# Filler matmuls on the tensor engine around the first transposes of the opening phase

A Trainium2 kernel in raw Bass, reviewed for correctness before it was run.

## The reference

~~~python
import numpy as np
import jax
import jax.numpy as jnp
def _softmax(x, axis=-1):
    return jax.nn.softmax(x, axis=axis)
def _gelu(x):
    return jax.nn.gelu(x, approximate=True)
def _silu(x):
    return jax.nn.silu(x)
def _sigmoid(x):
    return jax.nn.sigmoid(x)
def _layernorm(x, axis=-1, eps=1e-05):
    m = jnp.mean(x, axis=axis, keepdims=True)
    v = jnp.var(x, axis=axis, keepdims=True)
    return (x - m) / jnp.sqrt(v + eps)
def _scatter_add(tgt, idx, src, axis=0):
    return tgt.at[idx].add(src)
def _segment_sum(src, seg, n):
    return jax.ops.segment_sum(src, seg, n)
kernel_name = 'mk_macaron_d1_jaxref_r4_055775'
def setup_inputs(seed: int=0):
    np.random.seed(seed)
    _w = jnp.asarray
    def _L0_attn_setup():
        import jax, jax.numpy as jnp
        import numpy as np
        D_MODEL = 256
        D_STATE = 16
        D_CONV = 4
        EXPAND = 2
        D_INNER = D_MODEL * EXPAND
        B_SZ = 2
        SEQ = 1024
        key = jax.random.key(seed)
        ks = jax.random.split(key, 11)
        rn = lambda i, shape, scale=1.0: jax.random.normal(ks[i], shape, jnp.float32) * scale
        return {'x': rn(0, (B_SZ, SEQ, D_MODEL)), 'W_in': rn(1, (D_MODEL, D_INNER), D_MODEL ** (-0.5)), 'b_in': rn(2, (D_INNER,), 0.01), 'conv_w': rn(3, (D_INNER, 1, D_CONV), 0.1), 'conv_b': rn(4, (D_INNER,), 0.01), 'A': rn(5, (D_STATE, D_STATE), 0.1), 'Bp': rn(6, (D_STATE,)), 'Cp': rn(7, (D_STATE,)), 'Dp': rn(8, (1,)), 'W_out': rn(9, (D_INNER, D_MODEL), D_INNER ** (-0.5)), 'b_out': rn(10, (D_MODEL,), 0.01)}
    _L0_attn_in = _L0_attn_setup()
    def _L0_ffn_setup():
        import jax, jax.numpy as jnp
        import numpy as np
        B, S, H, F, E = (1, 512, 256, 512, 8)
        def _swiglu(x, wg, wu, wd):
            return jax.nn.silu(x @ wg.T) * (x @ wu.T) @ wd.T
        key = jax.random.key(seed)
        ks = jax.random.split(key, 8)
        sc = 1.0 / np.sqrt(H)
        scf = 1.0 / np.sqrt(F)
        return {'hidden_states': jax.random.normal(ks[0], (B, S, H), jnp.float32), 'gate_w': jax.random.normal(ks[1], (E, H), jnp.float32) * sc, 'shared_gate': jax.random.normal(ks[2], (F, H), jnp.float32) * sc, 'shared_up': jax.random.normal(ks[3], (F, H), jnp.float32) * sc, 'shared_down': jax.random.normal(ks[4], (H, F), jnp.float32) * scf, 'r_gate': jax.random.normal(ks[5], (E, F, H), jnp.float32) * sc, 'r_up': jax.random.normal(ks[6], (E, F, H), jnp.float32) * sc, 'r_down': jax.random.normal(ks[7], (E, H, F), jnp.float32) * scf}
    _L0_ffn_in = _L0_ffn_setup()
    _d = {'L0_attn_x': _L0_attn_in['x'], 'L0_attn_W_in': _L0_attn_in['W_in'], 'L0_attn_b_in': _L0_attn_in['b_in'], 'L0_attn_conv_w': _L0_attn_in['conv_w'], 'L0_attn_conv_b': _L0_attn_in['conv_b'], 'L0_attn_A': _L0_attn_in['A'], 'L0_attn_Bp': _L0_attn_in['Bp'], 'L0_attn_Cp': _L0_attn_in['Cp'], 'L0_attn_Dp': _L0_attn_in['Dp'], 'L0_attn_W_out': _L0_attn_in['W_out'], 'L0_attn_b_out': _L0_attn_in['b_out'], 'L0_ffn_gate_w': _L0_ffn_in['gate_w'], 'L0_ffn_shared_gate': _L0_ffn_in['shared_gate'], 'L0_ffn_shared_up': _L0_ffn_in['shared_up'], 'L0_ffn_shared_down': _L0_ffn_in['shared_down'], 'L0_ffn_r_gate': _L0_ffn_in['r_gate'], 'L0_ffn_r_up': _L0_ffn_in['r_up'], 'L0_ffn_r_down': _L0_ffn_in['r_down']}
    _x0 = _d['L0_attn_x']
    _d['L0_attn_x'] = jax.random.normal(jax.random.fold_in(jax.random.key(seed), 1), (2, 2048, 256), dtype=_x0.dtype)
    del _x0
    return _d
def reference(L0_attn_x, L0_attn_W_in, L0_attn_b_in, L0_attn_conv_w, L0_attn_conv_b, L0_attn_A, L0_attn_Bp, L0_attn_Cp, L0_attn_Dp, L0_attn_W_out, L0_attn_b_out, L0_ffn_gate_w, L0_ffn_shared_gate, L0_ffn_shared_up, L0_ffn_shared_down, L0_ffn_r_gate, L0_ffn_r_up, L0_ffn_r_down):
    def _L0_attn_ref(x, W_in, b_in, conv_w, conv_b, A, Bp, Cp, Dp, W_out, b_out):
        import jax, jax.numpy as jnp
        import numpy as np
        D_MODEL = 256
        D_STATE = 16
        D_CONV = 4
        EXPAND = 2
        D_INNER = D_MODEL * EXPAND
        B_SZ = 2
        SEQ = 1024
        Bsz, S, _ = x.shape
        d_inner = W_in.shape[1]
        u = x @ W_in + b_in
        u = u.transpose(0, 2, 1)
        u = jax.lax.conv_general_dilated(u, conv_w, window_strides=(1,), padding=[(D_CONV - 1, 0)], dimension_numbers=('NCH', 'OIH', 'NCH'), feature_group_count=d_inner) + conv_b[None, :, None]
        u = u.transpose(0, 2, 1)
        At = jnp.tanh(A)
        def step(h, u_t):
            h = jnp.einsum('ij,bdj->bdi', At, h) + u_t[..., None] * Bp
            y = jnp.einsum('j,bdj->bd', Cp, h) + Dp[0] * u_t
            return (h, y)
        h0 = jnp.zeros((Bsz, d_inner, Bp.shape[0]), x.dtype)
        _, ys = jax.lax.scan(step, h0, u.transpose(1, 0, 2))
        y = jax.nn.silu(ys.transpose(1, 0, 2))
        return y @ W_out + b_out
    def _L0_ffn_ref(hidden_states, gate_w, shared_gate, shared_up, shared_down, r_gate, r_up, r_down):
        import jax, jax.numpy as jnp
        import numpy as np
        B, S, H, F, E = (1, 512, 256, 512, 8)
        def _swiglu(x, wg, wu, wd):
            return jax.nn.silu(x @ wg.T) * (x @ wu.T) @ wd.T
        b, s, h = hidden_states.shape
        x = hidden_states.reshape(-1, h)
        shared_out = _swiglu(x, shared_gate, shared_up, shared_down)
        logits = x @ gate_w.T
        top_id = jnp.argmax(logits, axis=-1)
        score = jax.nn.sigmoid(jnp.max(logits, axis=-1))
        xs = x * score[:, None]
        def body(acc, ws):
            wg, wu, wd, e = ws
            xe = jnp.where((top_id == e)[:, None], xs, 0.0)
            return (acc + _swiglu(xe, wg, wu, wd), None)
        acc0 = jnp.zeros_like(x)
        routed_out, _ = jax.lax.scan(body, acc0, (r_gate, r_up, r_down, jnp.arange(E)))
        return (shared_out + routed_out).reshape(b, s, h)
    x = L0_attn_x
    x = x + 0.5 * _L0_ffn_ref(_layernorm(x, axis=-1), L0_ffn_gate_w, L0_ffn_shared_gate, L0_ffn_shared_up, L0_ffn_shared_down, L0_ffn_r_gate, L0_ffn_r_up, L0_ffn_r_down)
    x = x + _L0_attn_ref(_layernorm(x, axis=-1), L0_attn_W_in, L0_attn_b_in, L0_attn_conv_w, L0_attn_conv_b, L0_attn_A, L0_attn_Bp, L0_attn_Cp, L0_attn_Dp, L0_attn_W_out, L0_attn_b_out)
    x = x + 0.5 * _L0_ffn_ref(_layernorm(x, axis=-1), L0_ffn_gate_w, L0_ffn_shared_gate, L0_ffn_shared_up, L0_ffn_shared_down, L0_ffn_r_gate, L0_ffn_r_up, L0_ffn_r_down)
    return x
_drawn_inputs = setup_inputs
def setup_inputs(seed=0):
    import zlib
    import numpy as np
    out = dict(_drawn_inputs(seed))
    spreads = {}
    factors = {'L0_attn_b_in': 5.005, 'L0_attn_b_out': 4.562}
    for name, (base, spread) in spreads.items():
        noise = np.random.default_rng([zlib.crc32(name.encode()), seed]).standard_normal(out[name].shape)
        drawn = base * np.exp(spread * noise) if base else spread * noise
        out[name] = jnp.asarray(drawn.astype(out[name].dtype))
    for name, factor in factors.items():
        out[name] = (out[name] * factor).astype(out[name].dtype)
    return out
~~~

## The kernel before

This version passed the check below.

Parts that the change does not touch are left out, as marked.

~~~python
from contextlib import ExitStack
import concourse.bass as bass
from concourse import mybir
F32 = mybir.dt.float32
F32R = mybir.dt.float32r
BF16 = mybir.dt.bfloat16
I32 = mybir.dt.int32
ALU = mybir.AluOpType
ACT = mybir.ActivationFunctionType
AX = mybir.AxisListType
P = 128
LN_EPS = 1e-5
def build(nc, x, w_routed, w_shared, gate_w, w_in, w_out, vecs, b_in, b_out, ssm_a, ssm_bc, ssm_d, out):
    T, H = x.shape
    E, _, W = w_routed.shape
    C = w_in.shape[2]
    N = ssm_a.shape[0]
    KB = H // P
    FB = W // (2 * KB * P + H)
    F = FB * P
    CB = C // P
    GT = 4
    GN = GT * P
    NT = T // P
    NG = NT // GT
    NB = 2
    GB = NG // NB
    NH = NG // 2
    NS = NT + E - 1
    RING = 3
    ROW_RING = 5
    assert NS % RING == 0 and W == 2 * KB * F + FB * H and GT == CB == FB
    UP0, DN0 = KB * F, 2 * KB * F
    ZERO_STORES = -(-NS // (2 * GT))
    CH = 2 * P
    NC = GB * GN // CH
    FH = KB * P
    RG = 32
    xt = x.rearrange("(t p) h -> p t h", p=P)
    ot = out.rearrange("(t p) h -> p t h", p=P)
    xs_dram = nc.dram_tensor("xs_sorted", (NS * P, H), F32, kind="Internal").ap()
    ys_dram = nc.dram_tensor("ys_sorted", (NS * P, H), F32, kind="Internal").ap()
    xt_dram = nc.dram_tensor("xT_kept", (NG * P, KB * GN), F32, kind="Internal").ap()
# ... lines 44 to 46 left out
    k_dram = nc.dram_tensor("k_padded", (1, P + CH), F32, kind="Internal")
    s_dram = nc.dram_tensor("step_response", (NC, CH), F32, kind="Internal")
    with ExitStack() as ctx:
        def sb(name, shape, dt, stack=ctx):
            return stack.enter_context(nc.sbuf_tensor(name, shape, dt))
        def sem(name):
            return ctx.enter_context(nc.semaphore(name))
# ... lines 54 to 68 left out
        ones = sb("ones", [P, P], BF16)
        ones_r = sb("ones_r", [P, P], F32R)
        gw_f = sb("gw_f", [P, KB, RG], F32)
        tt_hi = sb("tt_hi", [P, CH], F32R)
# ... lines 73 to 79 left out
        HH = sb("HH", [P, NB, FH], F32R)
# ... lines 81 to 113 left out
        PQ = sb("PQ", [N, 2, 2, N], F32)
        At = sb("At", [N, N], F32)
        VO = sb("VO", [N, 2, CH], F32)
        SS = sb("SS", [N, CH], F32)
        GS = sb("GS", [N, 1 + NC], F32)
        CP = sb("CP", [N, NC], F32)
        RS = sb("RS", [N, P], F32)
        QR = sb("QR", [N, P], F32)
        OQ = sb("OQ", [N, CH], F32)
        VR = sb("VR", [P, 2, P], F32)
        QF = sb("QF", [P, P], F32)
        ST = sb("ST", [NC, CH], F32)
        kpad = sb("kpad", [1, P + CH], F32)
        HV = sb("HV", [P, CH], F32)
# ... lines 128 to 163 left out
        def bank(name):
            return ctx.enter_context(nc.psum_tensor(name, [P, 512], F32))
        B = [bank(f"bank{i}") for i in range(8)]
        XT = B[0:2]
        LG = B[0]
        G2, U2, D2 = B[2:4], B[4:6], B[6:8]
        UB, ZB, OB, SB_ = B[2:4], B[4:6], B[6:8], B[1]
        PF = (B[0], G2[0])
        R1_LG = (D2[0],) * (FB + 1) + (G2[1], U2[1], G2[1])
        LAST_LG = D2[0]
        y_hi, y_lo = hT_hi, hT_lo
# ... lines 175 to 180 left out
        s_zid = sem("identity_cleared")
        s_const = sem("constants_made")
        s_setp = sem("power_products_done")
        s_setv = sem("power_columns_copied")
# ... lines 185 to 314 left out
        ORDER = ((0, 7, 1, 2, 4, 5, 6, 3), (6, 7, 0, 1, 2, 3, 4, 5))
# ... lines 316 to 327 left out
        KEPT = (ORDER[0][2:], tuple(n_of(g) for g in ORDER[1][2:]))
# ... lines 329 to 335 left out
        ON_ACT = (1, 3, 4, 5)
        ON_DVE = (0, 2, 6, 7)
# ... lines 338 to 342 left out
        LATE = half_groups(1, 1)
        ADDED = [{}, {3: (LATE[0],)}, {2: (LATE[1],), FB: (LATE[2],)}]
        GATHERED = (6, 7, LATE[0], 0, LATE[1], 1, LATE[2], 2)
        def added(g): return 1 + LATE.index(g)
        def live(n): return 0 <= n < NG
        def mm3(pe, o, a_hi, a_lo, b_hi, b_lo, start, stop):
            pe.matmul(o, a_hi, b_hi, start=start, stop=False, skip_group_check=True)
            pe.matmul(o, a_lo, b_hi, start=False, stop=False, skip_group_check=True)
            return pe.matmul(o, a_hi, b_lo, start=False, stop=stop, skip_group_check=True)
        @block.tensor
        def _(pe):
            def setup_ssm(step):
                if step == 0:
                    pe.wait_ge(s_seta, 1)
                kw = dict(skip_group_check=True)
                o = B[7]
                pe.wait_ge(s_setv, 1 + step)
# ... lines 360 to 373 left out
            def setup_response():
                pe.wait_ge(s_setv, 12)
                kw = dict(skip_group_check=True)
                pe.matmul(B[0][0:1, 0:CH], bc[:, 1:2], VO[:, 0, :], start=True, stop=True, **kw)
                pe.matmul(B[0][0:N, CH:2 * CH], At[:, :], VO[:, 1, :], start=False, stop=True, **kw)
# ... lines 379 to 382 left out
            def setup_rows():
                pe.wait_ge(s_rsv, 2)
                kw = dict(skip_group_check=True)
                for s in range(2):
                    pe.matmul(B[0][:, s * P:(s + 1) * P], anti[:, :], VR[:, 1 - s, :], start=(s == 0), stop=True, **kw)
# ... lines 388 to 390 left out
            def setup_toeplitz():
                pe.wait_ge(s_hank, 16)
                pe.wait_ge(s_flv, 2)
                pe.matmul(B[1][:, 0:CH], anti[:, :], HV[:, :], start=True, stop=True,
                          skip_group_check=True).then_inc(s_tzp, 1)
            def transposes(place, ready_sem, ready, cuts, copies, banks=XT):
                pe.wait_ge(ready_sem, ready)
# ... lines 398 to 406 left out
            def logits(f, bank=LG):
                pe.wait_ge(s_xf, 2 * f + 2)
                xTf = xTf_r1(f) if f < NG else xTf_r1(0)
                for kb in range(KB):
                    for r in range(P // RG):
                        rs = slice(r * RG, (r + 1) * RG)
                        tokens = xTf[:, kb, :].rearrange("p (t q) -> p t q", t=GT)[:, :, rs]
                        mm = pe.matmul(bank[rs, 0:P], gw_f[:, kb, :], tokens, start=(kb == 0), stop=(kb == KB - 1),
                                       skip_group_check=True, tile_position=(0, r * RG))
                mm.then_inc(s_lg, 1)
            def prefix(L, o):
                pe.wait_ge(s_oh, L + 1)
                pe.matmul(o[:, 0:NT * E], upper[:, :], oh[:, :, :].rearrange("p t e -> p (t e)"),
                          start=True, stop=True, skip_group_check=True)
                pe.matmul(o[:, NT * E:2 * NT * E], ones[:, :], oh[:, :, :].rearrange("p t e -> p e t"),
                          start=False, stop=True, skip_group_check=True).then_inc(s_pf, 1)
            def shared_gu(L, g, fb, between=None):
                n = c_s(L, g)
# ... lines 425 to 437 left out
            def shared_down(L, g, fb, tokens=range(GT)):
                n = c_s(L, g)
                pe.wait_ge(s_hl, 4 * n + fb + 1)
                for t in tokens:
                    ts = slice(t * P, (t + 1) * P)
                    cs = slice(DN0 + fb * H, DN0 + (fb + 1) * H)
                    mm = mm3(pe, D2[t // 2][:, (t % 2) * H:(t % 2 + 1) * H], hT_hi[:, fb, ts],
                             hT_lo[:, fb, ts], ws_hi[:, cs], ws_lo[:, cs],
                             start=(fb == 0 and t % 2 == 0), stop=(fb == FB - 1))
# ... lines 447 to 495 left out
            MXT, MG, MU, MHT, MY = B[0], B[2], B[3], B[4], B[6]
# ... lines 497 to 502 left out
            def m_gate_up(L, s, e, par):
                q = L * NS + s
                pe.wait_ge(s_wl, e + (L * E + 1))
                pe.wait_ge(s_mxl, q + 1)
                for o, c0, done in ((MG, 0, s_mg), (MU, UP0, s_mu)):
                    for kb in range(KB):
                        cs = par * W + (c0 + kb * F)
                        wh = wr_hi[:, :, :].rearrange("p a w -> p (a w)")[:, bass.ds(cs, F)]
                        wl = wr_lo[:, :, :].rearrange("p a w -> p (a w)")[:, bass.ds(cs, F)]
                        mm = mm3(pe, o[:, :], xT_hi[:, kb, 0:P], xT_lo[:, kb, 0:P], wh, wl,
                                 start=(kb == 0), stop=(kb == KB - 1))
                    mm.then_inc(done, 1)
            def m_down(L, s, par):
                q = L * NS + s
                pe.wait_ge(s_mhl, q + 1)
                for fb in range(FB):
                    cs = par * W + (DN0 + fb * H)
                    wh = wr_hi[:, :, :].rearrange("p a w -> p (a w)")[:, bass.ds(cs, H)]
                    wl = wr_lo[:, :, :].rearrange("p a w -> p (a w)")[:, bass.ds(cs, H)]
                    mm = mm3(pe, MY[:, 0:H], hT_hi[:, fb, 0:P], hT_lo[:, fb, 0:P], wh, wl,
                             start=(fb == 0), stop=(fb == FB - 1))
                mm.then_inc(s_slot, 1)
            def m_transpose_h(L, s):
                pe.wait_ge(s_mh, L * NS + s + 1)
                for fb in range(FB):
                    mm = pe.transpose(MHT[:, fb * P:(fb + 1) * P], hf[:, 0, fb * P:(fb + 1) * P],
                                      ident[:, :])
                mm.then_inc(s_mth, 1)
            def expert_of(s):
                e = pe.value_load(slot_e[0:1, bass.ds(s, 1)], min_val=0, max_val=E - 1)
                return e, e % 2
            def routed_steps(L, s0, use0, count):
                prev, now = expert_of(s0 - 1)[1], None
                for a in range(count):
                    s = s0 + a
                    m_transpose(L, s + 1, (a + 2) % RING, use0 + (a + 2) // RING)
                    m_down(L, s - 1, prev)
                    if now is None:
                        now = expert_of(s)[1]
                    following = expert_of(s + 1)
                    m_transpose_h(L, s)
                    m_gate_up(L, s + 1, *following)
                    prev, now = now, following[1]
                return prev, now
            def routed_slots(L):
                pe.wait_ge(s_tab, L + 1)
                pe.wait_ge(s_end, 1)
                m_gate_up(L, 0, *expert_of(0))
                m_transpose(L, 1, 1, 0)
                following = expert_of(1)
                m_transpose_h(L, 0)
                m_gate_up(L, 1, *following)
                each = 3 * RING
                loops = (NS - 2) // each
                done = each * loops
                pe.wait_ge(s_add, 2 * (L * NG + NH + 1))
                with pe.Fori(0, loops) as h:
                    routed_steps(L, each * h + 1, RING * h, each)
                prev, now = routed_steps(L, done + 1, done // RING, NS - 2 - done)
                m_down(L, NS - 2, prev)
                m_transpose_h(L, NS - 1)
                m_down(L, NS - 1, now)
            def w_in_sums():
                pe.wait_ge(s_wio, 48)
                pe.wait_ge(s_ye, NS)
                for kb in range(KB):
                    pe.matmul(B[7][:, :], f32(ones_r[:, :]), wio_raw[:, 0, kb * C:(kb + 1) * C],
                              start=(kb == 0), stop=False, skip_group_check=True)
                pe.matmul(B[7][:, :], neg1[:, :], bi_f[:, :], start=False, stop=True,
                          skip_group_check=True).then_inc(s_csum, 1)
            def mix_chunk(n, c, seen):
                b = n % NB
                pe.wait_ge(s_xnl, n + 1)
                if c == 0 and n > 0:
                    pe.wait_ge(s_zl, KB * n)
                for kb in range(KB):
                    for s in range(2):
                        fs = slice(kb * P, (kb + 1) * P)
                        cs = slice(c * CH + s * P, (c + 1) * CH)
                        mm3(pe, ZB[kb][:, cs], xh[:, 2 * c + s, fs], xl[:, 2 * c + s, fs],
                            tt_hi[:, 0:CH - s * P], tt_lo[:, 0:CH - s * P],
                            start=(c == 0 and s == 0), stop=False)
                if c == 1:
                    pe.wait_ge(s_hhl, 2 * n + 1)
                elif n > 1:
                    pe.wait_ge(s_hhl, 2 * n - 2)
                for kb in range(KB):
                    mm = pe.matmul(ZB[kb][:, c * CH:(c + 1) * CH], HH[:, b, kb * P:(kb + 1) * P], oo[:, :],
                                   start=False, stop=True, skip_group_check=True)
                    if c == 1:
                        mm.then_inc(s_zp, 1)
                if c == 0 and n > 0:
                    pe.wait_ge(s_hhl, 2 * n)
                if seen > 0:
                    pe.wait_ge(s_xf, 2 * f_ln3(seen - 1) + 2)
                so = SB_[:, 0:FH]
                for s in range(2):
                    pe.matmul(so, va[:, s, :], xh[:, 2 * c + s, :], start=(s == 0), stop=False,
                              skip_group_check=True)
                    pe.matmul(so, vb[:, s, :], xl[:, 2 * c + s, :], start=False, stop=False,
                              skip_group_check=True)
                pe.matmul(so, qq[:, :], HH[:, b, :], start=False, stop=True,
                          skip_group_check=True).then_inc(s_stp, 1)
            def w_in_part(n, cb):
                pe.wait_ge(s_zl, KB * (n + 1))
                q = 4 * n + cb
                if q >= 2:
                    pe.wait_ge(s_v, q - 1)
                cs = slice(cb * P, (cb + 1) * P)
                for kb in range(KB):
                    mm = mm3(pe, UB[cb % 2][:, :], win_hi[:, kb, cs], win_lo[:, kb, cs], xT_hi[:, kb, :],
                             xT_lo[:, kb, :], start=(kb == 0), stop=(kb == KB - 1))
                mm.then_inc(s_um, 1)
            def b_out_part(n):
                if n == 0:
                    pe.wait_ge(s_add, 2 * NG)
                else:
                    pe.wait_ge(s_x2, 2 * n)
                for t in range(GT):
                    pe.matmul(OB[t // 2][:, (t % 2) * H:(t % 2 + 1) * H], ones_r[:, :], bo_hl[:, :],
                              start=(t % 2 == 0), stop=False, skip_group_check=True)
            def w_out_part(n, cb):
                pe.wait_ge(s_yl, 4 * n + cb + 1)
                for t in range(GT):
                    ts = slice(t * P, (t + 1) * P)
                    mm = mm3(pe, OB[t // 2][:, (t % 2) * H:(t % 2 + 1) * H], y_hi[:, cb, ts], y_lo[:, cb, ts],
                             wout_hi[:, cb, :], wout_lo[:, cb, :], start=False, stop=(cb == CB - 1))
                    if cb == CB - 1 and t % 2 == 1:
                        mm.then_inc(s_o, 1)
                if cb < CB - 1:
                    mm.then_inc(s_oc, 1)
            def ln3_transposes(n, states, cuts=0):
                pe.wait_ge(s_hhl, states)
                if cuts == 0:
                    pe.wait_ge(s_lgc, f_ln3(n))
                transposes(1, s_xn3, n + 1, cuts, f_ln3(n))
            def attention():
                for n in range(NG + 1):
                    if live(n - 2):
                        w_out_part(n - 2, 1)
                        w_out_part(n - 2, 2)
                        w_out_part(n - 2, 3)
                    if live(n) and n > 0:
                        w_in_part(n, 0)
                        w_in_part(n, 1)
                    if live(n - 3):
                        ln3_transposes(n - 3, 2 * min(n + 1, NG))
                    if live(n - 1):
                        b_out_part(n - 1)
                    if live(n + 1):
                        mix_chunk(n + 1, 0, max(n - 2, 0))
                    if live(n - 1):
                        w_out_part(n - 1, 0)
                    if live(n):
                        w_in_part(n, 2)
                    if live(n + 1):
                        mix_chunk(n + 1, 1, max(n - 2, 0))
                    if live(n):
                        w_in_part(n, 3)
                    if live(n - 3) and n < NG:
                        logits(f_ln3(n - 3))
            def attention_end():
                g = ORDER[1][0]
                pe.wait_ge(s_v, 4 * NG)
                pe.wait_ge(s_zl, KB * NG)
                logits(f_ln3(NG - 3), U2[1])
                w_out_part(NG - 1, 1)
                w_out_part(NG - 1, 2)
                w_out_part(NG - 1, 3)
                shared_gu(1, g, 0)
                ln3_transposes(NG - 2, 2 * NG, c_s(1, g) + 1)
                pe.wait_ge(s_lgc, f_ln3(NG - 2))
                shared_gu(1, g, 1)
                pe.wait_ge(s_x2, 2 * NG)
                logits(f_ln3(NG - 2), D2[1])
                shared_gu(1, g, 2, lambda: ln3_transposes(NG - 1, 2 * NG, c_s(1, g) + 1))
                logits(f_ln3(NG - 1), LAST_LG)
                shared_gu(1, g, 3)
                pe.wait_ge(s_sg, 4 * c_s(1, g) + 3)
                prefix(1, PF[1])
                pe.wait_ge(s_lgc, 2 * NG)
                for fb in range(FB):
                    shared_down(1, g, fb)
            pe.sem_inc(s_slot, 1)
            def r1_transposes(g):
                ready_sem, ready = xn_ready(g)
                transposes(g % 2, ready_sem, ready, min(g, 1), f_r1(g))
            def r1_logits(g):
                if g == 0:
                    pe.wait_ge(s_late, 16 * 4)
                    pe.wait_ge(s_gwz, 1)
                if 1 <= g < FB + 1:
                    pe.wait_ge(s_lgc, g)
                elif g == FB + 1:
                    pe.wait_ge(s_sg, FB)
                elif g == FB + 2:
                    pe.wait_ge(s_h, FB)
                elif g == FB + 3:
                    pe.wait_ge(s_lgc, g - 1)
                logits(f_r1(g), R1_LG[g])
            setup_ssm(0)
            setup_ssm(1)
            pe.wait_ge(s_const, 2)
            r1_transposes(0)
            pe.wait_ge(s_wsl, 1)
            shared_gu(0, 0, 0)
            r1_logits(0)
            setup_ssm(2)
            r1_transposes(1)
            shared_gu(0, 0, 1)
            r1_logits(1)
            r1_transposes(2)
            setup_ssm(3)
            setup_ssm(4)
            r1_logits(2)
            setup_ssm(5)
            r1_transposes(3)
            pe.wait_ge(s_wsl, 2)
            shared_gu(0, 0, 2)
            r1_logits(3)
            setup_ssm(6)
            r1_transposes(4)
            shared_gu(0, 0, 3)
            r1_logits(4)
            r1_transposes(5)
            setup_ssm(7)
            setup_ssm(8)
            r1_logits(5)
            r1_transposes(6)
            setup_ssm(9)
            setup_ssm(10)
            r1_logits(6)
            r1_transposes(7)
            pe.wait_ge(s_wsl, 3)
            pe.wait_ge(s_setv, 12)
            pe.wait_ge(s_lgc, FB + 1)
            shared_down(0, 0, 0)
            r1_logits(7)
            shared_down(0, 0, 1)
            shared_down(0, 0, 2)
            shared_down(0, 0, 3)
            shared(0, 0)
            routed_slots(0)
            shared(0, 1)
            attention()
            attention_end()
            shared(1, 0)
            routed_slots(1)
            shared(1, 1)
        @block.scalar
        def _(act):
            def hi(o, i):
                return act.activation(o, i, ACT.Copy)
            def xt_hi(m):
                for kb in range(KB):
                    act.wait_ge(s_xt, 2 * m + kb + 1)
                    hi(xT_hi[:, kb, :], XT[kb][:, :]).then_inc(s_xh, 1)
            def xt_kept_hi(L, g):
                p = place_s(L, g)
                if g == half_groups(L, 1)[0]:
                    act.wait_ge(s_mu, (L + 1) * NS)
                else:
                    act.wait_ge(s_u, 4 * c_s(L, g))
                act.wait_ge(s_xg[p], loaded_s(L, g))
                for kb in range(KB):
                    hi(xT_hi[:, kb, :], kept_part(p, kb)).then_inc(s_xh, 1)
            def xt_copy(m, dst=xTf, banks=XT):
                for kb in range(KB):
                    act.wait_ge(s_xt, 2 * m + kb + 1)
                    act.activation(dst[:, kb, :], banks[kb][:, :], ACT.Copy).then_inc(s_xf, 1)
            def s_silu(L, g, fb):
                act.wait_ge(s_g, 4 * c_s(L, g) + fb + 1)
                act.activation(sg[:, fb % 2, :], G2[fb % 2][:, :], ACT.Silu).then_inc(s_sg, 1)
            def s_hi(L, g, fb):
                act.wait_ge(s_h, 4 * c_s(L, g) + fb + 1)
                hi(hT_hi[:, fb, :], hf[:, fb % 2, :]).then_inc(s_hh, 1)
            def shared_group(L, half, i):
                groups = half_groups(L, half)
                g = groups[i]
                s_silu(L, g, 0)
                if L == 0 and half == 0 and i == 0:
                    prefix_copy(L)
                for fb in range(1, FB):
                    s_silu(L, g, fb)
                    if L == 0 and half == 0 and fb == 2 and i == 1:
                        act.wait_ge(s_flp, 1)
                        hi(va[:, :, :].rearrange("p s m -> p (s m)"), B[0][:, 0:CH])
                        hi(vb[:, :, :].rearrange("p s m -> p (s m)"), B[0][:, 0:CH])
                        hi(oo[:, :], B[0][:, CH:2 * CH])
                        hi(qq[:, :], QF[:, :]).then_inc(s_fla, 1)
                    if L == 0 and half == 0 and fb == 2 and i == 3:
                        act.wait_ge(s_tzp, 1)
                        hi(tt_hi[:, :], B[1][:, 0:CH]).then_inc(s_tza, 1)
                    s_hi(L, g, fb - 1)
                s_hi(L, g, FB - 1)
                if g != groups[-1]:
                    xt_kept_hi(L, groups[i + 1])
            def prefix_copy(L):
                act.wait_ge(s_pf, L + 1)
                act.activation(pfx[:, :, :, :].rearrange("p a t e -> p (a t e)"), PF[L][:, :],
                               ACT.Copy).then_inc(s_pfc, 1)
            def scores(L):
                act.wait_ge(s_mx, L + 1)
                act.activation(score[:, :], mx[:, :], ACT.Sigmoid).then_inc(s_sc, 1)
            def shared(L, half):
                groups = half_groups(L, half)
                for i, g in enumerate(groups):
                    if L == 0 and half == 1 and g == groups[-1]:
                        ln2_apply(0)
                        ln2_hi(0)
                    shared_group(L, half, i)
                    if L == 0 and half == 1 and i == 0:
                        cut_w_io()
            MXT, MG, MHT, MY = B[0], B[2], B[4], B[6]
            def m_x_hi(L, s):
                act.wait_ge(s_mt, L * NS + s + 1)
                hi(xT_hi[:, :, 0:P], MXT[:, 0:KB * P].rearrange("p (k t) -> p k t", k=KB)).then_inc(s_mxh, 1)
            def m_y(L, s, j, use, fresh):
                act.wait_ge(s_slot, L * NS + s + 2)
                if not fresh:
                    act.wait_ge(s_yst[j], 16 * (L * (NS // RING) + use))
                act.activation(rows[:, GT + j, :], MY[:, 0:H], ACT.Copy, scale=0.5).then_inc(s_ye, 1)
            def routed_body(L, i, first=False, last=False):
                for j in range(RING):
                    s = i * RING + j
                    act.wait_ge(s_mg, L * NS + s + 1)
                    act.activation(sg[:, 0, :], MG[:, :], ACT.Silu).then_inc(s_msg, 1)
                    if not (last and j == RING - 1):
                        m_x_hi(L, s + 1)
                    if not (first and j == 0):
                        m_y(L, s - 1, (j - 1) % RING, i - (j == 0), L == 0 and first)
                    act.wait_ge(s_mth, L * NS + s + 1)
                    hi(hT_hi[:, :, 0:P], MHT[:, :].rearrange("p (f t) -> p f t", f=FB)).then_inc(s_mhh, 1)
                if last:
                    xt_kept_hi(L, half_groups(L, 1)[0])
                    m_y(L, i * RING + RING - 1, RING - 1, i, False)
            def routed_slots(L):
                m_x_hi(L, 0)
                routed_body(L, 0, first=True)
                with act.Fori(1, NS // RING - 1) as i:
                    routed_body(L, i)
                routed_body(L, NS // RING - 1, last=True)
            def ln2_apply(n):
                p, g = NG + n % 2, group_of(n)
                act.wait_ge(s_nb2, n + 1)
                if n > 0:
                    act.wait_ge(s_xnl, n)
                for t in range(GT):
                    ins = act.activation(xg[:, 0, t, :], acc[:, g * GT + t, :], ACT.Identity,
                                         bias=shift[:, p, t:t + 1], scale=rstd[:, p, t:t + 1])
                ins.then_inc(s_xa, 1)
            def ln2_hi(n):
                act.wait_ge(s_xa, n + 1)
                if n > 0:
                    act.wait_ge(s_stp, 2 * n)
                hi(xh[:, :, :], xg[:, 0, :, :]).then_inc(s_xnh, 1)
            def state_hi(n, c):
                act.wait_ge(s_stp, 2 * n + c + 1)
                hi(HH[:, n % NB, :], SB_[:, 0:FH]).then_inc(s_hhh, 1)
            def mix_hi(n):
                if n > 0:
                    act.wait_ge(s_um, 4 * n)
                for kb in range(KB):
                    act.wait_ge(s_zp, KB * n + kb + 1)
                    hi(xT_hi[:, kb, :], ZB[kb][:, :]).then_inc(s_zh, 1)
            def ln3_apply(n):
                p = g = group_of(n)
                act.wait_ge(s_nb3, n + 1)
                if n > 0:
                    act.wait_ge(s_xt, 2 * t_ln3(n))
                for t in range(GT):
                    ins = act.activation(xg[:, 1, t, :], acc[:, g * GT + t, :], ACT.Identity,
                                         bias=shift[:, p, t:t + 1], scale=rstd[:, p, t:t + 1])
                ins.then_inc(s_xn3, 1)
            def ln3_copy(n):
                if n - 1 in KEPT[1]:
                    act.wait_ge(s_xc[(n - 1) % 2], stored(1, n - 1))
                xt_copy(t_ln3(n))
            def first_tap(n, cb):
                q = 4 * n + cb
                act.wait_ge(s_um, q + 1)
                if n + 2 < NG:
                    if n >= 4:
                        act.wait_ge(s_hc, n - 3)
                    act.activation(halo[:, n % 4, cb, :], UB[cb % 2][:, GN - 3:GN], ACT.Copy)
                if n >= 2:
                    act.wait_ge(s_yl, q - 7)
                act.activation(v[:, n % 2, cb, :], UB[cb % 2][:, :], ACT.Copy,
                               scale=vec[:, cb, 3:4]).then_inc(s_tap3, 1)
            def y_silu(n, cb):
                act.wait_ge(s_vb, 4 * n + cb + 1)
                act.activation(v[:, n % 2, cb, :], v[:, n % 2, cb, :], ACT.Silu).then_inc(s_y, 1)
            def y_round(n, cb):
                act.wait_ge(s_y, 4 * n + cb + 1)
                if n > 0:
                    if cb < CB - 1:
                        act.wait_ge(s_oc, 3 * (n - 1) + cb + 1)
                    else:
                        act.wait_ge(s_o, 2 * n)
                hi(y_hi[:, cb, :], v[:, n % 2, cb, :]).then_inc(s_yh, 1)
            def attention():
                ln2_apply(1)
                state_hi(0, 0)
                state_hi(0, 1)
                mix_hi(0)
# ... lines 908 to 1034 left out
        def _(dve):
# ... lines 1036 to 1067 left out
            def ln3_stats(n):
                wait_apart(dve, s_x2, 2 * n + 2)
                norm_stats(n, group_of(n), 2 + n % 2, group_of(n), s_st3, s_mv3)
            def copy_logits(g, count, bank=LG):
                dve.wait_ge(s_lg, count)
                dve.transpose(tiles(lg, g).rearrange("p t e -> p (t e)"), bank[:, 0:P]).then_inc(s_lgc, 1)
            steps = [0]
# ... lines 1075 to 1078 left out
            def choose(L):
                def b3(ap):
                    return ap.unsqueeze(2).to_broadcast([P, NT, E])
                dve.wait_ge(s_lgc, (L + 1) * NG)
                dve.wait_ge(s_const, 11)
                dve.tensor_reduce(mx[:, :], lg[:, :, 0:E], AX.X, ALU.max).then_inc(s_mx, 1)
                dve.wait_ge(s_mx, L + 1)
# ... lines 1086 to 1137 left out
            def setup_b_out():
                dve.wait_ge(s_late, 16 * 4)
                dve.wait_ge(s_const, 10)
                dve.tensor_copy(bo_hl[0:1, :], bo_f[:, :]).then_inc(s_bo, 1)
                dve.wait_ge(s_bo, 1)
# ... lines 1143 to 1145 left out
            def add_shared(L, g, halves=(0, 1)):
                n = c_s(L, g)
                dve.wait_ge(s_scl, n + 1)
                for a in halves:
                    dve.wait_ge(s_d, 2 * n + a + 1)
                    half = acc[:, bass.ds(g * GT + 2 * a, 2), :]
                    dve.scalar_tensor_tensor(half, D2[a][:, :].rearrange("p (t h) -> p t h", t=2), 0.5, half,
                                             ALU.mult, ALU.add).then_inc(s_add, 1)
            def shared_group(L, half, i):
# ... lines 1155 to 1267 left out
            SCALED = ({}, {2: (5,), FB: (6,)}, {1: (7,)}, {})
            MXT, MU, MHT = B[0], B[3], B[4]
# ... lines 1270 to 1349 left out
            def attention_end():
# ... lines 1351 to 1365 left out
                s_mult(1, g, 1)
                copy_logits(group_of(n - 1), f_ln3(n - 1) + 1, D2[1])
                s_lo(1, g, 1)
                dve.wait_ge(s_hl, 4 * c_s(1, g) + 1)
# ... lines 1370 to 1391 left out
            def setup_start():
                dve.wait_ge(s_small, 16 * 2)
                dve.wait_ge(s_const, 1)
                dve.tensor_copy(VO[:, :, 0:1].squeeze(2), bc[:, :])
                dve.tensor_copy(SS[:, 0:1], bc[:, 0:1])
# ... lines 1397 to 1488 left out
        def _(pool):
# ... lines 1490 to 1653 left out
            def pstep(ins, n):
                ins.then_inc(s_const, 1)
                pool.wait_ge(s_const, n)
            pool.memset(mhalf[:, :], -0.5)
            pool.memset(ident[:, :], 0.0).then_inc(s_zid, 1)
# ... lines 1659 to 1664 left out
            pstep(pool.memset(zeros[:, :, :], 0.0), 4)
            pool.memset(f32(ones_r[:, :]), 1.0)
            pool.memset(neg1[:, :], -1.0)
            pool.memset(f32(bo_hl[:, :]), 0.0)
# ... lines 1669 to 1836 left out
def kernel(L0_attn_x, L0_attn_W_in, L0_attn_b_in, L0_attn_conv_w, L0_attn_conv_b, L0_attn_A, L0_attn_Bp,
# ... lines 1838 to 1849 left out
    A = np.asarray(L0_attn_A)
# ... lines 1851 to 1868 left out
    aps = {k: nc.dram_tensor(k, a.shape, mybir.dt.from_np(a.dtype), kind="ExternalInput").ap()
           for k, a in arrays.items()}
    out = nc.dram_tensor("out", (nb * s, h), F32, kind="ExternalOutput").ap()
# ... lines 1872 to 1875 left out
~~~

## The change

At the start of the kernel the tensor engine has little dense work while inputs and weights arrive, so its clock gate stays at half rate. The change adds `keep_clock`, which issues short runs of throwaway 128-column matmuls of `ones_r` with itself, 12 before the first transposes and 22 after them. The wait on `s_const` is raised from 2 to 5 so that `ones_r` has been filled before it is read. The products go to a corner of the down-projection bank `D2[1]`, which real work uses only later and starts afresh with `start=True`.

~~~diff
--- before.py
+++ after.py
@@ -699,12 +699,17 @@
                     pe.wait_ge(s_h, FB)
                 elif g == FB + 3:
                     pe.wait_ge(s_lgc, g - 1)
                 logits(f_r1(g), R1_LG[g])
+            def keep_clock(count):
+                for _ in range(count):
+                    pe.matmul(D2[1][:, 0:P], ones_r[:, :], ones_r[:, :], start=True, stop=True, skip_group_check=True)
             setup_ssm(0)
             setup_ssm(1)
-            pe.wait_ge(s_const, 2)
+            pe.wait_ge(s_const, 5)
+            keep_clock(12)
             r1_transposes(0)
+            keep_clock(22)
             pe.wait_ge(s_wsl, 1)
             shared_gu(0, 0, 0)
             r1_logits(0)
             setup_ssm(2)
~~~

## The check

The check is the build for the chip, then a run in the instruction-level simulator with its race detector on. The run must end, and the outputs must be finite and agree with the reference within bounds. The ways it can end:

A. it passes
B. a data race: two accesses to the same memory (SBUF, PSUM or DRAM) that nothing orders, a PSUM bank conflict among them
C. a semaphore race: a wait that different increments can meet, or an increment or clear that is not ordered with a wait and can change what the wait sees
D. deadlock or hang: instructions wait on each other for ever, whether the build finds the cycle, the simulator stops, or the run times out
E. NaN or inf turns up in an output or on the way
F. wrong values: finite, but they differ from the reference by more than the check allows
G. a read of memory that was never written or still holds another tile's data, or an access out of bounds
H. the build refuses the kernel: no space, an operand or instruction that the hardware rules do not allow, or a check of the builder such as low-precision accumulation
I. the chip stops the program with an error

## The review, before the run

**Purpose.** The Trainium skill's TensorE page says the array runs at half clock until about 3.4 µs of sustained activity. Filler matmuls are therefore a sensible idea. The questions are what they read, and where they write.

**Operand `ones_r`.** Pool fills it with `pool.memset(f32(ones_r[:, :]), 1.0)`, directly after `pstep(..., 4)`. The visible memsets that follow carry no increment, so the fifth increment of `s_const` comes from a later Pool instruction. `pe.wait_ge(s_const, 5)` therefore covers the fill, given Pool's in-order completion, which `mhalf` already relies on. Looks safe.

**Old condition.** 5 implies 2, so the identity needed by `r1_transposes(0)` is still covered. Nothing visible in the Pool start-up waits for PE, so no cycle appears.

**Legality.** The operands are 128×128 F32R and the output is 128 fp32 columns in one bank. `b_out_part` already uses `ones_r` as a stationary operand, and `mix_chunk` has moving operands 128 columns wide. `skip_group_check=True` is set. Safe.

**Destination bank.** `G2, U2, D2 = B[2:4], B[4:6], B[6:8]` makes `D2[1]` the same tensor as `B[7]`. `setup_ssm` contains `o = B[7]`, so the state-space power products live in that bank.

The protocol there is a ping-pong between PE and DVE:
- PE runs `pe.wait_ge(s_setv, 1 + step)`, multiplies into `B[7]`, and signals `s_setp` ("power_products_done").
- DVE copies the result out and raises `s_setv` ("power_columns_copied").
- The start contributes 1 and the eleven steps (0 to 10) contribute 11. This matches the `s_setv` value of 12 that `setup_response` waits for.

In numbers:
- `setup_ssm(0)` waits for 1.
- `setup_ssm(1)` waits for 2, meaning step 0 has been copied.
- The copy of step 1 is known to be done only at `s_setv >= 3`. That wait sits at the head of `setup_ssm(2)`.
- The new order is `setup_ssm(1)`, `pe.wait_ge(s_const, 5)`, `keep_clock(12)`, and only much later `setup_ssm(2)`.

The first twelve fillers therefore write `B[7][:, 0:128]` on all partitions with only `s_setv >= 2` known. DVE may not have started reading step 1's product. `s_const` is Pool's counter of constants and says nothing about DVE's copy.

`setup_ssm(0)` also waits for `s_seta`, so the `s_const` wait is probably already met and PE would go straight on. Program order on PE does not help, because the other party is DVE.

Column choice offers no escape. The Trainium skill's PSUM page says two engines in the same bank and quadrant collide even on disjoint columns. The fillers cover all four quadrants, including the one holding the 16-row results. If columns also overlap, the product there is replaced by 128.0 and later powers made from it are spoiled.

The kernel itself shows the required guard. Before the first real use of `D2[1]` under that name, `shared_down(0, 0, 0)`, PE executes `pe.wait_ge(s_setv, 12)`. `keep_clock` skips that ownership rule.

**Second run.** `keep_clock(22)` follows `r1_transposes(0)`, whose ready wait may or may not lie behind DVE's copy. This does not rescue the first run. The remaining setup steps follow on PE in order, so they are not themselves a hazard.

**Other banks.** The transposes use `B[0:2]`, the first gate and up products use `B[2:6]`, and the logits of group 0 use `D2[0]` = `B[6]`. The fillers touch none of them.

**Later contents of `D2[1]`.** `shared_down` begins each bank with `start=True`, so leftover 128.0 values there are harmless.

**Least trusted place.** The first `keep_clock(12)`, between `setup_ssm(1)` and DVE's copy out of `B[7]`. The hidden lines of `setup_ssm` could only close this by waiting for `s_setv >= 3` at the end of step 1, which the wait at its head makes unlikely.

Chances: A 5%, B 84%, C 1%, D 1%, E 2%, F 4%, G 1%, H 2%, I 0%.

Forecast: B

## The result

The version failed with a data race.

~~~text
PsumBankConflict: PSUM bank conflict (core 0): DVE READ(bank7) and the earlier PE WRITE(bank7) both use PSUM bank 7, partitions 0-31, and nothing orders them: the earlier instruction is PE instruction #52 and engine DVE is only synchronized with PE instructions through #30. Two engines may not access one 2048-byte PSUM bank within the same 32-partition quadrant at the same time, reads included and whether or not their bytes overlap (here partitions 0-127 on PE and 0-15 on DVE): the bank is one single-ported RAM per partition and the hardware does not arbitrate. On trn2 the NEFF runs to completion and NRT reports TRAINIUM_NC_ERROR_TYPE_PSUM_COLLISION (NRT_EXEC_COMPLETED_WITH_ERR, code 1004), a colliding read can return corrupted data and a colliding Activation or DVE write is mostly dropped; measured for every pairing of a PE write, an Activation read or write and a DVE read or write in one block, clean across quadrants and across banks. Order the two with a semaphore wait, or put them on different banks. (neuron-cc's scheduler fences such pairs, in a pass concourse does not run; Tile serializes the accesses to each PSUM bank.)
Prior Instruction I-109 :  PE Matmult out=[dt.float32@bank7_set:[[512, 128], [1, 128]]] in=[dt.float32r@ones_r_set:[[128, 128], [1, 128]], dt.float32r@ones_r_set:[[128, 128], [1, 128]]] start_tensor_calc=True stop_tensor_calc=True tile_size=(128, 128) tile_position=(0, 0) 
Current Instruction I-7461 : DVE TensorCopy wait:S[power_products_done]>=2 out=[dt.float32@VO_set+2:[[512, 16], [256, 2], [1, 2]]] in=[dt.float32@bank7_set:[[512, 16], [128, 2], [1, 2]]] 
~~~

## The repair

A later version passed the same check. Against the failing version:

~~~diff
--- before.py
+++ after.py
@@ -696,19 +696,19 @@
                 elif g == FB + 1:
                     pe.wait_ge(s_sg, FB)
                 elif g == FB + 2:
                     pe.wait_ge(s_h, FB)
                 elif g == FB + 3:
                     pe.wait_ge(s_lgc, g - 1)
                 logits(f_r1(g), R1_LG[g])
             def keep_clock(count):
                 for _ in range(count):
-                    pe.matmul(D2[1][:, 0:P], ones_r[:, :], ones_r[:, :], start=True, stop=True, skip_group_check=True)
+                    pe.matmul(D2[0][:, 0:P], ones_r[:, :], ones_r[:, :], start=True, stop=True, skip_group_check=True)
             setup_ssm(0)
             setup_ssm(1)
             pe.wait_ge(s_const, 5)
             keep_clock(12)
             r1_transposes(0)
             keep_clock(22)
             pe.wait_ge(s_wsl, 1)
             shared_gu(0, 0, 0)
             r1_logits(0)
~~~

## Why

**The fault.** `G2, U2, D2 = B[2:4], B[4:6], B[6:8]` makes `D2[1]` the same PSUM tensor as `B[7]`. At this point `B[7]` is in use, because `setup_ssm` has `o = B[7]` for the power products. The added line `pe.matmul(D2[1][:, 0:P], ones_r[:, :], ones_r[:, :], start=True, ...)` therefore writes a bank whose contents DVE still has to copy out.

**Order of events.**
1. PE runs `setup_ssm(0)` after `s_setv >= 1`, then `setup_ssm(1)` after `s_setv >= 2`, by `pe.wait_ge(s_setv, 1 + step)`.
2. The value 2 shows that step 0 was copied. The copy of step 1 is first known at 3, which PE waits for only at the head of `setup_ssm(2)`.
3. Before the change, the code between those two calls, as far as it is printed, stayed within banks 0 to 6 and left bank 7 alone. The change puts `keep_clock(12)` and `keep_clock(22)` there.
4. The one new wait, `pe.wait_ge(s_const, 5)`, counts Pool's constants. It orders the fill of `ones_r` before the fillers and orders nothing against DVE.

**The message.** The reader is a DVE TensorCopy with `wait:S[power_products_done]>=2` and output `VO_set+2`, two columns wide. `setup_start` fills `VO[:, :, 0:1]`. With doubling, step 0 then fills column 1 and step 1 fills columns 2 and 3, so this is step 1's copy.

Its wait orders DVE behind PE only "through #30". The filler is PE instruction #52, and by the message nothing makes PE wait for the copy before it; the wait at the head of `setup_ssm(2)` comes only after both filler runs.

The two accesses share more than a bank. The filler writes columns 0 to 127 on partitions 0-127. The copy reads columns 0-1 and 128-129 on partitions 0-15. Columns 0-1 overlap, and a product of 128 ones with 128 ones is 128.0, so a filler that lands first destroys half of what the copy fetches.

**The repair.** One token changes: `D2[1]` becomes `D2[0]`, which is `B[6]`.
- The printed code between kernel start and the fillers has no other user of bank 6.
- Its first real use is `logits(f_r1(0), R1_LG[0])`, with `R1_LG[0] = D2[0]`. PE issues it after both filler runs, so it follows them in PE program order.
- That call begins each row group with `start=(kb == 0)` and overwrites the same columns 0 to 127, so no 128.0 survives.
- As far as the code is printed, DVE first reads the bank in `copy_logits`, after `s_lg`, which the logits themselves raise.

This is a cure: the fillers and DVE no longer share a bank in that interval. The passing run confirms it. The `s_const` wait, the counts 12 and 22 and the operands stay as they were, so they had no part in the fault.

**Not settled.** The message does not say which filler #52 is. Nor is it shown whether the second run of fillers would race by itself, since `r1_transposes(0)` waits on a semaphore whose source is in lines left out. No run shows whether the fillers save time.

## On a chip

It can fail there, when the two accesses overlap in time. The Trainium skill's PSUM page measures a TensorE write against a VectorE read in one bank and quadrant as a `PSUM_COLLISION` (status 1004) that can return wrong data. By the code, even without a simultaneous access, a filler that lands before the copy replaces columns 0-1 with 128.0, which would spoil step 1's power columns. No chip run is shown.

## The review in hindsight

The review forecast B and named the right conflict, fillers against DVE's copy of step 1 in bank 7. Whether the reported filler #52 belongs to the first run, its least trusted place, is not shown. The deciding step was resolving the alias, "makes `D2[1]` the same tensor as `B[7]`", and then counting `s_setv`: 2 is known when `setup_ssm(1)` starts, while step 1's copy is known only at 3. It also saw that the added `s_const` wait belongs to Pool and says nothing about DVE.

It left the column overlap open ("If columns also overlap"), because the lines with the products' columns are left out. The tool message settles it: columns 0-1 are shared. The review did not need that, since it argued by bank and quadrant. It also cleared `ones_r` and the raised wait, and the repaired version passes with both unchanged.

## What to carry to other kernels

When filler or warm-up work gets a scratch destination in PSUM, resolve every alias of that bank and list who uses it at that moment, not only who uses it under the name written. If the bank's last producer hands its result to another engine, find the wait that proves the copy is finished and place the filler after it, or look for another bank and check there that every earlier access by other engines is known to be finished, that the next use is ordered after the filler, and that it overwrites what the filler left. A wait added to make the operands ready does not by itself protect the destination. Disjoint columns would not help either, because PSUM conflicts are by bank and 32-partition quadrant.
